# A change to a kernel

A Trainium2 kernel in Tile. Each change is traced through the code before it is run; then its result is given, and at the end why.

## The inputs

From the reference program:

~~~python
kernel_name = 'mk_seq_postln_d1_jaxref_r8_3449e5'
~~~

The reference program's inputs, by name, type and shape:

~~~text
L0_attn_x: float32 [2, 1024, 256]
L0_attn_Wq: float32 [256, 256]
L0_attn_Wk: float32 [256, 64]
L0_attn_Wv: float32 [256, 64]
L0_attn_Wo: float32 [256, 256]
L0_ffn_router_w: float32 [8, 256]
L0_ffn_gate_up_proj: float32 [8, 256, 1024]
L0_ffn_down_proj: float32 [8, 512, 256]
L0_ffn_shared_gate_w: float32 [256, 512]
L0_ffn_shared_up_w: float32 [256, 512]
L0_ffn_shared_down_w: float32 [512, 256]
~~~

## The kernel

This version passes the check below.

~~~python
from contextlib import ExitStack
import concourse.bass as bass
import concourse.tile as tile
from concourse import mybir
from concourse.bass import ts
from concourse.masks import make_identity
from concourse._compat import with_exitstack
F32 = mybir.dt.float32
AF = mybir.ActivationFunctionType
ALU = mybir.AluOpType
AX = mybir.AxisListType
PSUM = bass.MemoryType.PSUM
P = 128
N_HEAD = 16
N_KV = 4
REP = N_HEAD // N_KV
HD = 16
PAD = 32
EPS = 1e-5
LOWEST = -3.4e38
MASKED = -3.0e38
def alibi_slopes():
    start = 2.0 ** (-(2.0 ** (-(4 - 3))))
    return [start * start**i for i in range(N_KV)]
@with_exitstack
def attn_moe_postln_kernel(
    ctx: ExitStack,
    tc: tile.TileContext,
    x: bass.AP,
    Wq: bass.AP,
    Wk: bass.AP,
    Wv: bass.AP,
    Wo: bass.AP,
    router_w: bass.AP,
    gate_up: bass.AP,
    down: bass.AP,
    sh_gate: bass.AP,
    sh_up: bass.AP,
    sh_down: bass.AP,
    out: bass.AP,
):
    nc = tc.nc
    B, T, C = x.shape
    E, _, F2 = gate_up.shape
    FF = F2 // 2
    KC = C // P
    FC = FF // P
    QT = T // P
    NTT = B * QT
    TB = 512
    TPB = TB // P
    scale = 1.0 / HD**0.5
    x_t = x.flatten_outer_dims().rearrange("(n p) c -> p n c", p=P)
    out_t = out.flatten_outer_dims().rearrange("(n p) c -> p n c", p=P)
    const = ctx.enter_context(tc.tile_pool(name="const", bufs=1))
    wpool = ctx.enter_context(tc.tile_pool(name="experts", bufs=2))
    stat = ctx.enter_context(tc.tile_pool(name="stat", bufs=4))
    xs = const.tile([P, NTT, C], F32, tag="xs", name="xs")
    wq_raw = const.tile([P, KC, C], F32, tag="wq_raw", name="wq_raw")
    wk_raw = const.tile([P, KC, N_KV * HD], F32, tag="wk_raw", name="wk_raw")
    wv_sb = const.tile([P, KC, N_KV * HD], F32, tag="wv", name="wv_sb")
    wo_pad = const.tile([P, REP, C], F32, tag="wo_pad", name="wo_pad")
    rw_raw = const.tile([E, C], F32, tag="rw_raw", name="rw_raw")
    nc.sync.dma_start(out=xs[:, 0:4, :], in_=x_t[:, 0:4, :])
    nc.scalar.dma_start(out=wk_raw, in_=Wk.rearrange("(c p) n -> p c n", p=P))
    nc.scalar.dma_start(out=wv_sb, in_=Wv.rearrange("(c p) n -> p c n", p=P))
    nc.scalar.dma_start(out=wq_raw, in_=Wq.rearrange("(c p) n -> p c n", p=P))
    for i in range(4, NTT, 4):
        nc.sync.dma_start(out=xs[:, i : i + 4, :], in_=x_t[:, i : i + 4, :])
    nc.gpsimd.memset(wo_pad, 0.0)
    for g in range(N_KV):
        nc.sync.dma_start(
            out=wo_pad[g * PAD : g * PAD + HD, :, :],
            in_=Wo[g * REP * HD : (g + 1) * REP * HD, :].rearrange("(r d) n -> d r n", d=HD),
        )
    nc.sync.dma_start(out=rw_raw, in_=router_w)
    def load_expert(e):
        wgu = wpool.tile([P, KC, F2], F32, tag="wgu", name=f"wgu_{e}")
        wd = wpool.tile([P, FC, C], F32, tag="wd", name=f"wd_{e}")
        if e < 0:
            nc.sync.dma_start(out=wgu[:, :, :FF], in_=sh_gate.rearrange("(c p) f -> p c f", p=P))
            nc.sync.dma_start(out=wgu[:, :, FF:], in_=sh_up.rearrange("(c p) f -> p c f", p=P))
            nc.sync.dma_start(out=wd, in_=sh_down.rearrange("(c p) n -> p c n", p=P))
        else:
            nc.sync.dma_start(out=wgu, in_=gate_up[e].rearrange("(c p) f -> p c f", p=P))
            nc.sync.dma_start(out=wd, in_=down[e].rearrange("(c p) n -> p c n", p=P))
        return wgu, wd
    weights = {e: load_expert(e) for e in (-1, 0)}
    ident = const.tile([P, P], F32, tag="ident", name="ident")
    make_identity(nc, ident)
    neg_half = const.tile([P, 1], F32, tag="neg_half", name="neg_half")
    nc.gpsimd.memset(neg_half, -0.5)
    wq_pad = const.tile([P, KC, N_HEAD, PAD], F32, tag="wq_pad", name="wq_pad")
    wk_pad = const.tile([P, KC, N_KV, REP, PAD], F32, tag="wk_pad", name="wk_pad")
    nc.gpsimd.memset(wk_pad, 0.0)
    nc.gpsimd.memset(wq_pad, 0.0)
    for c in range(KC):
        nc.vector.tensor_copy(
            wk_pad[:, c, :, :, 0:HD],
            wk_raw[:, c, :]
            .rearrange("p (g d) -> p g d", d=HD)
            .unsqueeze(2)
            .broadcast_to([P, N_KV, REP, HD]),
        )
        nc.vector.tensor_copy(
            wq_pad[:, c, :, 0:HD], wq_raw[:, c, :].rearrange("p (h d) -> p h d", d=HD)
        )
    bias = const.tile([P, N_KV, T], F32, tag="bias", name="bias")
    for g, slope in enumerate(alibi_slopes()):
        nc.gpsimd.iota(
            bias[:, g, :],
            [[1, T]],
            base=-(T - P),
            channel_multiplier=-1,
            allow_small_or_imprecise_dtypes=True,
        )
        nc.vector.tensor_scalar_mul(bias[:, g, :], bias[:, g, :], slope)
        nc.gpsimd.affine_select(
            out=bias[:, g, :],
            in_=bias[:, g, :],
            pattern=[[-1, T]],
            compare_op=ALU.is_ge,
            fill=MASKED,
            base=T - P,
            channel_multiplier=1,
        )
    sel = const.tile([E, E, P], F32, tag="sel", name="sel")
    nc.gpsimd.memset(sel, 1.0)
    nc.gpsimd.affine_select(
        out=sel,
        in_=sel,
        pattern=[[-1, E], [0, P]],
        compare_op=ALU.is_equal,
        fill=0.0,
        base=0,
        channel_multiplier=1,
    )
    iota_e = const.tile([P, E], F32, tag="iota_e", name="iota_e")
    nc.gpsimd.iota(
        iota_e, [[1, E]], base=0, channel_multiplier=0, allow_small_or_imprecise_dtypes=True
    )
    x1T = const.tile([P, KC, NTT * P], F32, tag="x1T", name="x1T")
    rwT = const.tile([P, KC, E], F32, tag="rwT", name="rwT")
    logits = const.tile([P, NTT, E], F32, tag="logits", name="logits")
    scT = const.tile([E, NTT * P], F32, tag="scT", name="scT")
    def layernorm(t):
        st = stat.tile([P, nc.vector.BN_STATS_DIM], F32, tag="bn", name="bn")
        mv = stat.tile([P, nc.vector.BN_AGGR_DIM], F32, tag="mv", name="mv")
        rstd = stat.tile([P, 1], F32, tag="rstd", name="rstd")
        nc.vector.bn_stats(st, t)
        nc.vector.bn_aggr(mv, st)
        nc.vector.tensor_scalar_add(rstd, mv[:, 1:2], EPS)
        nc.gpsimd.tensor_tensor(rstd, rstd, neg_half, ALU.pow)
        nc.vector.tensor_scalar(t, t, mv[:, 0:1], rstd, ALU.subtract, ALU.mult)
    with (
        tc.tile_pool(name="xT", bufs=1) as xTp,
        tc.tile_pool(name="qk", bufs=1) as qkp,
        tc.tile_pool(name="vp", bufs=2) as vp,
        tc.tile_pool(name="prob", bufs=2) as pp,
        tc.tile_pool(name="probT", bufs=4) as ptp,
        tc.tile_pool(name="y", bufs=2) as yp,
        tc.tile_pool(name="ps_s", bufs=2, space=PSUM) as ps_s,
        tc.tile_pool(name="ps_t", bufs=2, space=PSUM) as ps_t,
        tc.tile_pool(name="ps_y", bufs=1, space=PSUM) as ps_y,
        tc.tile_pool(name="ps_m", bufs=1, space=PSUM) as ps_m,
    ):
        rps = ps_m.tile([P, KC, E], F32, tag="m", name="rps")
        for c in range(KC):
            nc.tensor.transpose(rps[:, c, :], rw_raw[:, ts(c, P)], ident[:E, :E])
        nc.vector.tensor_copy(rwT, rps)
        for b in range(B):
            xT = xTp.tile([P, KC, T], F32, tag="xT", name=f"xT_{b}")
            for c in range(KC):
                for i in range(0, QT, 4):
                    tp = ps_t.tile([P, 4, P], F32, tag="t", name="xtp")
                    for j in range(4):
                        nc.tensor.transpose(tp[:, j, :], xs[:, b * QT + i + j, ts(c, P)], ident)
                    nc.any.tensor_copy(
                        out=xT[:, c, i * P : (i + 4) * P], in_=tp.rearrange("p a b -> p (a b)")
                    )
            qT, kT = [], []
            for g in range(N_KV):
                kTg = qkp.tile([P, T], F32, tag=f"kT{g}", name=f"kT{g}_{b}")
                qTg = qkp.tile([P, T], F32, tag=f"qT{g}", name=f"qT{g}_{b}")
                for i in range(0, T, 512):
                    for dst, w, s in (
                        (kTg, wk_pad[:, :, g].rearrange("p c r d -> p c (r d)"), None),
                        (
                            qTg,
                            wq_pad[:, :, g * REP : (g + 1) * REP].rearrange("p c r d -> p c (r d)"),
                            scale,
                        ),
                    ):
                        pj = ps_t.tile([P, 512], F32, tag="t", name="pj")
                        for c in range(KC):
                            nc.tensor.matmul(
                                pj,
                                lhsT=w[:, c, :],
                                rhs=xT[:, c, i : i + 512],
                                start=(c == 0),
                                stop=(c == KC - 1),
                            )
                        if s is None:
                            nc.vector.tensor_copy(dst[:, i : i + 512], pj)
                        else:
                            nc.scalar.activation(dst[:, i : i + 512], pj, AF.Copy, scale=s)
                qT.append(qTg)
                kT.append(kTg)
            v = vp.tile([P, QT, N_KV, PAD], F32, tag="v", name=f"v_{b}")
            nc.gpsimd.memset(v, 0.0)
            for i in range(QT):
                pv = ps_t.tile([P, N_KV, HD], F32, tag="t", name="pv")
                for c in range(KC):
                    nc.tensor.matmul(
                        pv.rearrange("p g d -> p (g d)"),
                        lhsT=xT[:, c, ts(i, P)],
                        rhs=wv_sb[:, c, :],
                        start=(c == 0),
                        stop=(c == KC - 1),
                    )
                nc.vector.tensor_copy(v[:, i, :, 0:HD], pv)
            for qt in range(QT):
                W = (qt + 1) * P
                tt = b * QT + qt
                sums = stat.tile([P, REP, N_KV], F32, tag="sums", name="sums")
                yT = ps_y.tile([P, REP, P], F32, tag="y", name="yT")
                for g in range(N_KV):
                    prob = pp.tile([P, REP, T], F32, tag="prob", name="prob")
                    mx = stat.tile([P, REP], F32, tag="mx", name="mx")
                    for r in range(REP):
                        rows = slice(r * PAD, (r + 1) * PAD)
                        s_ps = ps_s.tile([P, T], F32, tag="s", name="s_ps")
                        for k0 in range(0, W, 512):
                            k1 = min(W, k0 + 512)
                            nc.tensor.matmul(
                                s_ps[:, k0:k1],
                                lhsT=qT[g][rows, ts(qt, P)],
                                rhs=kT[g][rows, k0:k1],
                                start=True,
                                stop=True,
                            )
                        nc.vector.tensor_tensor_reduce(
                            out=prob[:, r, :W],
                            in0=s_ps[:, :W],
                            in1=bias[:, g, T - W : T],
                            scale=1.0,
                            scalar=LOWEST,
                            op0=ALU.add,
                            op1=ALU.max,
                            accum_out=mx[:, r : r + 1],
                        )
                    nmx = stat.tile([P, REP], F32, tag="nmx", name="nmx")
                    nc.vector.tensor_scalar_mul(nmx, mx, -1.0)
                    for r in range(REP):
                        nc.scalar.activation(
                            prob[:, r, :W],
                            prob[:, r, :W],
                            AF.Exp,
                            bias=nmx[:, r : r + 1],
                            accum_out=sums[:, r, g : g + 1],
                        )
                    for kt in range(qt + 1):
                        tp = ps_t.tile([P, REP, P], F32, tag="t", name="ptp")
                        for r in range(REP):
                            nc.tensor.transpose(tp[:, r, :], prob[:, r, ts(kt, P)], ident)
                        pT = ptp.tile([P, REP, P], F32, tag="pT", name="pT")
                        if kt % 2 == 0:
                            nc.scalar.copy(pT, tp)
                        else:
                            nc.vector.tensor_copy(pT, tp)
                        nc.tensor.matmul(
                            yT[g * PAD : (g + 1) * PAD].rearrange("p r q -> p (r q)"),
                            lhsT=v[:, kt, g, :],
                            rhs=pT.rearrange("p r q -> p (r q)"),
                            start=(kt == 0),
                            stop=(kt == qt),
                        )
                rs = stat.tile([P, REP, N_KV], F32, tag="rs", name="rs")
                nc.vector.reciprocal(rs, sums)
                rb = yp.tile([P, REP, N_KV, PAD], F32, tag="rb", name="rb")
                nc.vector.tensor_copy(rb, rs.unsqueeze(3).broadcast_to([P, REP, N_KV, PAD]))
                r_ps = ps_m.tile([P, REP, P], F32, tag="m", name="r_ps")
                for r in range(REP):
                    nc.tensor.matmul(
                        r_ps[:, r, :],
                        lhsT=rb[:, r].rearrange("p g d -> p (g d)"),
                        rhs=ident,
                        start=True,
                        stop=True,
                    )
                r_sb = yp.tile([P, REP, P], F32, tag="r_sb", name="r_sb")
                nc.scalar.copy(r_sb, r_ps)
                y_sb = yp.tile([P, REP, P], F32, tag="y_sb", name="y_sb")
                nc.vector.tensor_mul(y_sb, yT, r_sb)
                o_ps = ps_m.tile([P, C], F32, tag="m", name="o_ps")
                for r in range(REP):
                    nc.tensor.matmul(
                        o_ps,
                        lhsT=y_sb[:, r, :],
                        rhs=wo_pad[:, r, :],
                        start=(r == 0),
                        stop=(r == REP - 1),
                    )
                nc.vector.tensor_add(xs[:, tt, :], xs[:, tt, :], o_ps)
                layernorm(xs[:, tt, :])
                tp = ps_m.tile([P, KC, P], F32, tag="m", name="x1tp")
                for c in range(KC):
                    nc.tensor.transpose(tp[:, c, :], xs[:, tt, ts(c, P)], ident)
                nc.scalar.copy(x1T[:, :, ts(tt, P)], tp)
                lg = ps_m.tile([P, E], F32, tag="m", name="lg")
                for c in range(KC):
                    nc.tensor.matmul(
                        lg,
                        lhsT=x1T[:, c, ts(tt, P)],
                        rhs=rwT[:, c, :],
                        start=(c == 0),
                        stop=(c == KC - 1),
                    )
                nc.vector.tensor_copy(logits[:, tt, :], lg)
            lgb = logits[:, b * QT : (b + 1) * QT, :]
            full = [P, QT, E]
            top = stat.tile([P, QT], F32, tag="top", name="top")
            nc.vector.tensor_reduce(top, lgb, AX.X, ALU.max)
            cand = stat.tile(full, F32, tag="cand", name="cand")
            nc.vector.tensor_tensor(cand, lgb, top.unsqueeze(2).broadcast_to(full), ALU.is_equal)
            nc.vector.tensor_scalar_mul(cand, cand, -float(E))
            nc.vector.tensor_add(cand, cand, iota_e.unsqueeze(1).broadcast_to(full))
            first = stat.tile([P, QT], F32, tag="first", name="first")
            nc.vector.tensor_reduce(first, cand, AX.X, ALU.min)
            nc.vector.tensor_tensor(cand, cand, first.unsqueeze(2).broadcast_to(full), ALU.is_equal)
            sig = stat.tile([P, QT], F32, tag="sig", name="sig")
            nc.scalar.activation(sig, top, AF.Sigmoid)
            nc.vector.tensor_mul(cand, cand, sig.unsqueeze(2).broadcast_to(full))
            for i in range(0, QT, 4):
                tp = ps_m.tile([E, 4, P], F32, tag="m", name="sctp")
                for j in range(4):
                    nc.tensor.matmul(
                        tp[:, j, :], lhsT=cand[:, i + j, :], rhs=ident, start=True, stop=True
                    )
                t0 = (b * QT + i) * P
                nc.vector.tensor_copy(scT[:, t0 : t0 + 4 * P], tp.rearrange("e a b -> e (a b)"))
    with (
        tc.tile_pool(name="xr", bufs=2) as xrp,
        tc.tile_pool(name="h", bufs=2) as hp,
        tc.tile_pool(name="act", bufs=3) as actp,
        tc.tile_pool(name="ps_gu", bufs=2, space=PSUM) as ps_gu,
        tc.tile_pool(name="ps_b", bufs=1, space=PSUM) as ps_b,
        tc.tile_pool(name="ps_d", bufs=2, space=PSUM) as ps_d,
    ):
        for e in range(-1, E):
            if e not in weights:
                weights[e] = load_expert(e)
            wgu, wd = weights[e]
            for tb in range(NTT * P // TB):
                xin = x1T[:, :, ts(tb, TB)]
                if e >= 0:
                    sc_ps = ps_b.tile([P, TB], F32, tag="b", name="sc_ps")
                    nc.tensor.matmul(
                        sc_ps, lhsT=sel[:, e, :], rhs=scT[:, ts(tb, TB)], start=True, stop=True
                    )
                    xr = xrp.tile([P, KC, TB], F32, tag="xr", name="xr")
                    nc.vector.tensor_mul(
                        xr, xin, sc_ps.unsqueeze(1).broadcast_to([P, KC, TB])
                    )
                    xin = xr
                h = hp.tile([P, FC, TB], F32, tag="h", name="h")
                for f in range(FC):
                    gp = ps_gu.tile([P, TB], F32, tag="g", name="gp")
                    up = ps_gu.tile([P, TB], F32, tag="u", name="up")
                    for dst, off in ((gp, 0), (up, FF)):
                        for c in range(KC):
                            nc.tensor.matmul(
                                dst,
                                lhsT=wgu[:, c, off + f * P : off + (f + 1) * P],
                                rhs=xin[:, c, :],
                                start=(c == 0),
                                stop=(c == KC - 1),
                            )
                    sg = actp.tile([P, TB], F32, tag="sg", name="sg")
                    nc.scalar.activation(sg, gp, AF.Silu)
                    nc.vector.tensor_mul(h[:, f, :], sg, up)
                for i in range(0, TPB, 2):
                    dp = ps_d.tile([P, 2, C], F32, tag="d", name="dp")
                    for j in range(2):
                        for f in range(FC):
                            nc.tensor.matmul(
                                dp[:, j, :],
                                lhsT=h[:, f, ts(i + j, P)],
                                rhs=wd[:, f, :],
                                start=(f == 0),
                                stop=(f == FC - 1),
                            )
                    t0 = tb * TPB + i
                    nc.vector.tensor_add(xs[:, t0 : t0 + 2, :], xs[:, t0 : t0 + 2, :], dp)
                    if e == E - 1:
                        for j in range(2):
                            layernorm(xs[:, t0 + j, :])
                        nc.sync.dma_start(
                            out=out_t[:, t0 : t0 + 2, :], in_=xs[:, t0 : t0 + 2, :]
                        )
_INS = [
    "L0_attn_x",
    "L0_attn_Wq",
    "L0_attn_Wk",
    "L0_attn_Wv",
    "L0_attn_Wo",
    "L0_ffn_router_w",
    "L0_ffn_gate_up_proj",
    "L0_ffn_down_proj",
    "L0_ffn_shared_gate_w",
    "L0_ffn_shared_up_w",
    "L0_ffn_shared_down_w",
]
_OUTS = [((2, 1024, 256), "float32")]
def kernel(**inputs):
    import numpy as _np
    import concourse.bacc as _bacc
    import concourse.tile as _tile
    from concourse import mybir as _mybir
    from concourse.bass_utils import run_bass_kernel_spmd as _run
    nc = _bacc.Bacc("TRN2", target_bir_lowering=False, num_devices=1)
    arrays, args = {}, []
    for name in _INS:
        a = _np.ascontiguousarray(inputs[name])
        arrays[f"in_{name}_dram"] = a
        args.append(
            nc.dram_tensor(
                f"in_{name}_dram", a.shape, _mybir.dt.from_np(a.dtype), kind="ExternalInput"
            ).ap()
        )
    for i, (shape, dtype) in enumerate(_OUTS):
        dt = _mybir.dt.from_np(_np.dtype(dtype))
        args.append(nc.dram_tensor(f"out_{i}_dram", shape, dt, kind="ExternalOutput").ap())
    with _tile.TileContext(nc) as tc:
        attn_moe_postln_kernel(tc, *args)
    r = _run(nc, [arrays], core_ids=[0])
    got = tuple(r.results[0][f"out_{i}_dram"] for i in range(len(_OUTS)))
    return got[0]
~~~

## The check

Each version is built for the chip and then run in the instruction-level simulator with its race detector on. The run must end, and the outputs must be finite and agree with the reference within bounds. A version can fail by a data race, a semaphore race, a deadlock, NaN or inf, wrong values, a read of memory that it has not written, or a refusal by the build. The simulator fills memory that was never written with NaN and refuses most reads of bytes that still belong to an earlier tile. Tile gives a tile its slot at its first write; tiles of one tag take their slots in the order in which the code first writes them, while other ready work may be reordered; a deadlock over slots is found when the kernel is built. The race detector takes semaphore waits and drains, with what follows from them, as order. Queue order serves between TensorE's matmuls and transposes, except in the row-tile case below; on another engine it does not order a compute instruction's write after an earlier compute instruction's read, whatever the distance. It also counts as data races, when nothing orders them, two engines on one PSUM bank and 32-partition quadrant, reads included; two matmuls from different row tiles of one tiling mode into one bank and quadrant; and two Pool instructions in which different Q7 cores both read or both write the same 16 partitions, the cores being counted from each operand's start partition. A wait on an engine's compute instruction covers its earlier compute instructions. Most reads of SBUF or PSUM bytes last written under another tensor's name are refused, padding included.

## Change 1, to the kernel above

~~~diff
--- before.py
+++ after.py
@@ -16,8 +16,10 @@
 REP = N_HEAD // N_KV
 HD = 16
 PAD = 32
+ROW_POS = 0
+ROW_MAX = 1
+ROW_HEAD = 16
 EPS = 1e-5
-LOWEST = -3.4e38
 MASKED = -3.0e38
 def alibi_slopes():
     start = 2.0 ** (-(2.0 ** (-(4 - 3))))
@@ -49,6 +51,7 @@
     NTT = B * QT
     TB = 512
     TPB = TB // P
+    HALF = N_KV // 2
     scale = 1.0 / HD**0.5
     x_t = x.flatten_outer_dims().rearrange("(n p) c -> p n c", p=P)
     out_t = out.flatten_outer_dims().rearrange("(n p) c -> p n c", p=P)
@@ -59,20 +62,15 @@
     wq_raw = const.tile([P, KC, C], F32, tag="wq_raw", name="wq_raw")
     wk_raw = const.tile([P, KC, N_KV * HD], F32, tag="wk_raw", name="wk_raw")
     wv_sb = const.tile([P, KC, N_KV * HD], F32, tag="wv", name="wv_sb")
-    wo_pad = const.tile([P, REP, C], F32, tag="wo_pad", name="wo_pad")
+    wo_sb = const.tile([P, KC, C], F32, tag="wo", name="wo_sb")
     rw_raw = const.tile([E, C], F32, tag="rw_raw", name="rw_raw")
     nc.sync.dma_start(out=xs[:, 0:4, :], in_=x_t[:, 0:4, :])
     nc.scalar.dma_start(out=wk_raw, in_=Wk.rearrange("(c p) n -> p c n", p=P))
+    nc.scalar.dma_start(out=wq_raw, in_=Wq.rearrange("(c p) n -> p c n", p=P))
     nc.scalar.dma_start(out=wv_sb, in_=Wv.rearrange("(c p) n -> p c n", p=P))
-    nc.scalar.dma_start(out=wq_raw, in_=Wq.rearrange("(c p) n -> p c n", p=P))
     for i in range(4, NTT, 4):
         nc.sync.dma_start(out=xs[:, i : i + 4, :], in_=x_t[:, i : i + 4, :])
-    nc.gpsimd.memset(wo_pad, 0.0)
-    for g in range(N_KV):
-        nc.sync.dma_start(
-            out=wo_pad[g * PAD : g * PAD + HD, :, :],
-            in_=Wo[g * REP * HD : (g + 1) * REP * HD, :].rearrange("(r d) n -> d r n", d=HD),
-        )
+    nc.sync.dma_start(out=wo_sb, in_=Wo.rearrange("(c p) n -> p c n", p=P))
     nc.sync.dma_start(out=rw_raw, in_=router_w)
     def load_expert(e):
         wgu = wpool.tile([P, KC, F2], F32, tag="wgu", name=f"wgu_{e}")
@@ -90,40 +88,60 @@
     make_identity(nc, ident)
     neg_half = const.tile([P, 1], F32, tag="neg_half", name="neg_half")
     nc.gpsimd.memset(neg_half, -0.5)
-    wq_pad = const.tile([P, KC, N_HEAD, PAD], F32, tag="wq_pad", name="wq_pad")
-    wk_pad = const.tile([P, KC, N_KV, REP, PAD], F32, tag="wk_pad", name="wk_pad")
-    nc.gpsimd.memset(wk_pad, 0.0)
-    nc.gpsimd.memset(wq_pad, 0.0)
+    wq_pad = const.tile([P, KC, REP, N_KV, PAD], F32, tag="wq_pad", name="wq_pad")
+    wk_pad = const.tile([P, KC, N_KV, PAD], F32, tag="wk_pad", name="wk_pad")
+    nc.vector.memset(wk_pad, 0.0)
+    nc.vector.memset(wq_pad, 0.0)
     for c in range(KC):
         nc.vector.tensor_copy(
-            wk_pad[:, c, :, :, 0:HD],
-            wk_raw[:, c, :]
-            .rearrange("p (g d) -> p g d", d=HD)
-            .unsqueeze(2)
-            .broadcast_to([P, N_KV, REP, HD]),
+            wk_pad[:, c, :, ROW_HEAD : ROW_HEAD + HD],
+            wk_raw[:, c, :].rearrange("p (g d) -> p g d", d=HD),
         )
-        nc.vector.tensor_copy(
-            wq_pad[:, c, :, 0:HD], wq_raw[:, c, :].rearrange("p (h d) -> p h d", d=HD)
+        for g in range(N_KV):
+            nc.vector.tensor_scalar_mul(
+                wq_pad[:, c, :, g, ROW_HEAD : ROW_HEAD + HD],
+                wq_raw[:, c, g * REP * HD : (g + 1) * REP * HD].rearrange(
+                    "p (r d) -> p r d", d=HD
+                ),
+                scale,
+            )
+    rowsel = const.tile([P, 2], F32, tag="rowsel", name="rowsel")
+    qbias = const.tile([P, 1], F32, tag="qbias", name="qbias")
+    slopes = const.tile([P, N_KV], F32, tag="slopes", name="slopes")
+    nc.vector.tensor_reduce(rowsel[:, 0:1], ident[:, ROW_POS::PAD], AX.X, ALU.add)
+    nc.vector.tensor_reduce(rowsel[:, 1:2], ident[:, ROW_MAX::PAD], AX.X, ALU.add)
+    for g, slope in enumerate(alibi_slopes()):
+        nc.vector.tensor_scalar_mul(
+            slopes[:, g : g + 1], ident[:, g * PAD + ROW_POS : g * PAD + ROW_POS + 1], slope
         )
-    bias = const.tile([P, N_KV, T], F32, tag="bias", name="bias")
-    for g, slope in enumerate(alibi_slopes()):
-        nc.gpsimd.iota(
-            bias[:, g, :],
-            [[1, T]],
-            base=-(T - P),
-            channel_multiplier=-1,
-            allow_small_or_imprecise_dtypes=True,
-        )
-        nc.vector.tensor_scalar_mul(bias[:, g, :], bias[:, g, :], slope)
-        nc.gpsimd.affine_select(
-            out=bias[:, g, :],
-            in_=bias[:, g, :],
-            pattern=[[-1, T]],
-            compare_op=ALU.is_ge,
-            fill=MASKED,
-            base=T - P,
-            channel_multiplier=1,
-        )
+    nc.vector.tensor_reduce(qbias, slopes, AX.X, ALU.add)
+    kaug = const.tile([P, T], F32, tag="kaug", name="kaug")
+    nc.gpsimd.iota(
+        kaug, [[1, T]], base=0, channel_multiplier=0, allow_small_or_imprecise_dtypes=True
+    )
+    nc.vector.tensor_scalar(kaug, kaug, rowsel[:, 0:1], rowsel[:, 1:2], ALU.mult, ALU.add)
+    later = const.tile([P, P], F32, tag="later", name="later")
+    nc.gpsimd.memset(later, 0.0)
+    nc.gpsimd.affine_select(
+        out=later,
+        in_=later,
+        pattern=[[1, P]],
+        compare_op=ALU.is_ge,
+        fill=MASKED,
+        base=0,
+        channel_multiplier=-1,
+    )
+    mnegs = []
+    for i in range(2):
+        m = const.tile([P, REP, N_KV, PAD], F32, tag=f"mneg{i}", name=f"mneg{i}")
+        nc.gpsimd.memset(m, 0.0)
+        mnegs.append(m)
+    vs = []
+    for b in range(B):
+        v = const.tile([P, QT, N_KV, PAD], F32, tag=f"v{b}", name=f"v_{b}")
+        nc.gpsimd.memset(v, 0.0)
+        nc.gpsimd.memset(v[:, :, :, HD : HD + 1], 1.0)
+        vs.append(v)
     sel = const.tile([E, E, P], F32, tag="sel", name="sel")
     nc.gpsimd.memset(sel, 1.0)
     nc.gpsimd.affine_select(
@@ -154,169 +172,309 @@
         nc.vector.tensor_scalar(t, t, mv[:, 0:1], rstd, ALU.subtract, ALU.mult)
     with (
         tc.tile_pool(name="xT", bufs=1) as xTp,
-        tc.tile_pool(name="qk", bufs=1) as qkp,
-        tc.tile_pool(name="vp", bufs=2) as vp,
-        tc.tile_pool(name="prob", bufs=2) as pp,
-        tc.tile_pool(name="probT", bufs=4) as ptp,
+        tc.tile_pool(name="qk", bufs=2) as qkp,
+        tc.tile_pool(name="probT", bufs=3) as ptp,
+        tc.tile_pool(name="rowmax", bufs=2) as mp,
         tc.tile_pool(name="y", bufs=2) as yp,
-        tc.tile_pool(name="ps_s", bufs=2, space=PSUM) as ps_s,
-        tc.tile_pool(name="ps_t", bufs=2, space=PSUM) as ps_t,
+        tc.tile_pool(name="ps_st", bufs=3, space=PSUM) as ps_st,
         tc.tile_pool(name="ps_y", bufs=1, space=PSUM) as ps_y,
         tc.tile_pool(name="ps_m", bufs=1, space=PSUM) as ps_m,
+        tc.manual_schedule(engines={mybir.EngineType.PE}),
     ):
         rps = ps_m.tile([P, KC, E], F32, tag="m", name="rps")
         for c in range(KC):
             nc.tensor.transpose(rps[:, c, :], rw_raw[:, ts(c, P)], ident[:E, :E])
         nc.vector.tensor_copy(rwT, rps)
-        for b in range(B):
-            xT = xTp.tile([P, KC, T], F32, tag="xT", name=f"xT_{b}")
+        qT, kT, xT = {}, {}, {}
+        def do_xT(b, c, i):
+            if (c, i) == (0, 0):
+                xT[b] = xTp.tile([P, KC, T], F32, tag="xT", name=f"xT_{b}")
+            tp = ps_m.tile([P, 4, P], F32, tag="m", name="xtp")
+            for j in range(4):
+                nc.tensor.transpose(tp[:, j, :], xs[:, b * QT + i + j, ts(c, P)], ident)
+            nc.scalar.copy(xT[b][:, c, i * P : (i + 4) * P], tp.rearrange("p a b -> p (a b)"))
+        def project(b, w, i):
+            pj = ps_m.tile([P, 512], F32, tag="m", name="pj")
             for c in range(KC):
-                for i in range(0, QT, 4):
-                    tp = ps_t.tile([P, 4, P], F32, tag="t", name="xtp")
-                    for j in range(4):
-                        nc.tensor.transpose(tp[:, j, :], xs[:, b * QT + i + j, ts(c, P)], ident)
-                    nc.any.tensor_copy(
-                        out=xT[:, c, i * P : (i + 4) * P], in_=tp.rearrange("p a b -> p (a b)")
-                    )
-            qT, kT = [], []
-            for g in range(N_KV):
-                kTg = qkp.tile([P, T], F32, tag=f"kT{g}", name=f"kT{g}_{b}")
-                qTg = qkp.tile([P, T], F32, tag=f"qT{g}", name=f"qT{g}_{b}")
-                for i in range(0, T, 512):
-                    for dst, w, s in (
-                        (kTg, wk_pad[:, :, g].rearrange("p c r d -> p c (r d)"), None),
-                        (
-                            qTg,
-                            wq_pad[:, :, g * REP : (g + 1) * REP].rearrange("p c r d -> p c (r d)"),
-                            scale,
-                        ),
-                    ):
-                        pj = ps_t.tile([P, 512], F32, tag="t", name="pj")
-                        for c in range(KC):
-                            nc.tensor.matmul(
-                                pj,
-                                lhsT=w[:, c, :],
-                                rhs=xT[:, c, i : i + 512],
-                                start=(c == 0),
-                                stop=(c == KC - 1),
-                            )
-                        if s is None:
-                            nc.vector.tensor_copy(dst[:, i : i + 512], pj)
-                        else:
-                            nc.scalar.activation(dst[:, i : i + 512], pj, AF.Copy, scale=s)
-                qT.append(qTg)
-                kT.append(kTg)
-            v = vp.tile([P, QT, N_KV, PAD], F32, tag="v", name=f"v_{b}")
-            nc.gpsimd.memset(v, 0.0)
-            for i in range(QT):
-                pv = ps_t.tile([P, N_KV, HD], F32, tag="t", name="pv")
+                nc.tensor.matmul(
+                    pj,
+                    lhsT=w(c),
+                    rhs=xT[b][:, c, i : i + 512],
+                    start=(c == 0),
+                    stop=(c == KC - 1),
+                )
+            return pj
+        def do_k(b, i):
+            if i == 0:
+                kT[b] = qkp.tile([P, T], F32, tag="kT", name=f"kT_{b}")
+            pj = project(b, lambda c: wk_pad[:, c].rearrange("p g d -> p (g d)"), i)
+            nc.vector.tensor_add(kT[b][:, i : i + 512], pj, kaug[:, i : i + 512])
+        def do_q(b, r, i):
+            if (r, i) == (0, 0):
+                qT[b] = qkp.tile([P, REP, T], F32, tag="qT", name=f"qT_{b}")
+            pj = project(b, lambda c: wq_pad[:, c, r].rearrange("p g d -> p (g d)"), i)
+            nc.scalar.activation(qT[b][:, r, i : i + 512], pj, AF.Identity, bias=qbias)
+        def do_v(b, i):
+            pv = ps_m.tile([P, 4, N_KV, HD], F32, tag="m", name="pv")
+            for j in range(4):
                 for c in range(KC):
                     nc.tensor.matmul(
-                        pv.rearrange("p g d -> p (g d)"),
-                        lhsT=xT[:, c, ts(i, P)],
+                        pv[:, j].rearrange("p g d -> p (g d)"),
+                        lhsT=xT[b][:, c, ts(i + j, P)],
                         rhs=wv_sb[:, c, :],
                         start=(c == 0),
                         stop=(c == KC - 1),
                     )
-                nc.vector.tensor_copy(v[:, i, :, 0:HD], pv)
-            for qt in range(QT):
-                W = (qt + 1) * P
-                tt = b * QT + qt
-                sums = stat.tile([P, REP, N_KV], F32, tag="sums", name="sums")
-                yT = ps_y.tile([P, REP, P], F32, tag="y", name="yT")
-                for g in range(N_KV):
-                    prob = pp.tile([P, REP, T], F32, tag="prob", name="prob")
-                    mx = stat.tile([P, REP], F32, tag="mx", name="mx")
-                    for r in range(REP):
-                        rows = slice(r * PAD, (r + 1) * PAD)
-                        s_ps = ps_s.tile([P, T], F32, tag="s", name="s_ps")
-                        for k0 in range(0, W, 512):
-                            k1 = min(W, k0 + 512)
-                            nc.tensor.matmul(
-                                s_ps[:, k0:k1],
-                                lhsT=qT[g][rows, ts(qt, P)],
-                                rhs=kT[g][rows, k0:k1],
-                                start=True,
-                                stop=True,
-                            )
-                        nc.vector.tensor_tensor_reduce(
-                            out=prob[:, r, :W],
-                            in0=s_ps[:, :W],
-                            in1=bias[:, g, T - W : T],
-                            scale=1.0,
-                            scalar=LOWEST,
-                            op0=ALU.add,
-                            op1=ALU.max,
-                            accum_out=mx[:, r : r + 1],
-                        )
-                    nmx = stat.tile([P, REP], F32, tag="nmx", name="nmx")
-                    nc.vector.tensor_scalar_mul(nmx, mx, -1.0)
-                    for r in range(REP):
-                        nc.scalar.activation(
-                            prob[:, r, :W],
-                            prob[:, r, :W],
-                            AF.Exp,
-                            bias=nmx[:, r : r + 1],
-                            accum_out=sums[:, r, g : g + 1],
-                        )
-                    for kt in range(qt + 1):
-                        tp = ps_t.tile([P, REP, P], F32, tag="t", name="ptp")
-                        for r in range(REP):
-                            nc.tensor.transpose(tp[:, r, :], prob[:, r, ts(kt, P)], ident)
-                        pT = ptp.tile([P, REP, P], F32, tag="pT", name="pT")
-                        if kt % 2 == 0:
-                            nc.scalar.copy(pT, tp)
-                        else:
-                            nc.vector.tensor_copy(pT, tp)
-                        nc.tensor.matmul(
-                            yT[g * PAD : (g + 1) * PAD].rearrange("p r q -> p (r q)"),
-                            lhsT=v[:, kt, g, :],
-                            rhs=pT.rearrange("p r q -> p (r q)"),
-                            start=(kt == 0),
-                            stop=(kt == qt),
-                        )
-                rs = stat.tile([P, REP, N_KV], F32, tag="rs", name="rs")
-                nc.vector.reciprocal(rs, sums)
-                rb = yp.tile([P, REP, N_KV, PAD], F32, tag="rb", name="rb")
-                nc.vector.tensor_copy(rb, rs.unsqueeze(3).broadcast_to([P, REP, N_KV, PAD]))
-                r_ps = ps_m.tile([P, REP, P], F32, tag="m", name="r_ps")
+            nc.vector.tensor_copy(vs[b][:, i : i + 4, :, 0:HD], pv)
+        def projections(b):
+            for i in range(0, QT, 4):
+                for c in range(KC):
+                    yield lambda c=c, i=i: do_xT(b, c, i)
+            for i in range(0, T, 512):
+                yield lambda i=i: do_k(b, i)
                 for r in range(REP):
-                    nc.tensor.matmul(
-                        r_ps[:, r, :],
-                        lhsT=rb[:, r].rearrange("p g d -> p (g d)"),
-                        rhs=ident,
-                        start=True,
-                        stop=True,
-                    )
-                r_sb = yp.tile([P, REP, P], F32, tag="r_sb", name="r_sb")
-                nc.scalar.copy(r_sb, r_ps)
-                y_sb = yp.tile([P, REP, P], F32, tag="y_sb", name="y_sb")
-                nc.vector.tensor_mul(y_sb, yT, r_sb)
-                o_ps = ps_m.tile([P, C], F32, tag="m", name="o_ps")
-                for r in range(REP):
-                    nc.tensor.matmul(
-                        o_ps,
-                        lhsT=y_sb[:, r, :],
-                        rhs=wo_pad[:, r, :],
-                        start=(r == 0),
-                        stop=(r == REP - 1),
-                    )
-                nc.vector.tensor_add(xs[:, tt, :], xs[:, tt, :], o_ps)
-                layernorm(xs[:, tt, :])
-                tp = ps_m.tile([P, KC, P], F32, tag="m", name="x1tp")
-                for c in range(KC):
-                    nc.tensor.transpose(tp[:, c, :], xs[:, tt, ts(c, P)], ident)
-                nc.scalar.copy(x1T[:, :, ts(tt, P)], tp)
-                lg = ps_m.tile([P, E], F32, tag="m", name="lg")
-                for c in range(KC):
-                    nc.tensor.matmul(
-                        lg,
-                        lhsT=x1T[:, c, ts(tt, P)],
-                        rhs=rwT[:, c, :],
-                        start=(c == 0),
-                        stop=(c == KC - 1),
-                    )
-                nc.vector.tensor_copy(logits[:, tt, :], lg)
+                    yield lambda r=r, i=i: do_q(b, r, i)
+            for i in range(0, QT, 4):
+                yield lambda i=i: do_v(b, i)
+        rowmax = {}
+        def s_bursts(b, qt):
+            W = (qt + 1) * P
+            n = 1 if W <= 512 else 2
+            w = W // n
+            for r in range(REP):
+                for ch in range(n):
+                    for h in range(2):
+                        yield b, qt, r, ch, n, w, h
+        def start_s(burst):
+            b, qt, r, ch, n, w, h = burst
+            if (r, ch, h) == (0, 0, 0):
+                diag = mp.tile([P, REP, N_KV, P], F32, tag="diag", name="diag")
+                past = mp.tile([P, 2, REP, N_KV], F32, tag="past", name="past")
+                rowmax[b, qt] = diag, past
+            sp = ps_st.tile([P, HALF, 512], F32, tag="st", name="s_ps")
+            mms = [
+                lambda j=j: nc.tensor.matmul(
+                    sp[:, j, :w],
+                    lhsT=qT[b][(h * HALF + j) * PAD : (h * HALF + j + 1) * PAD, r, ts(qt, P)],
+                    rhs=kT[b][(h * HALF + j) * PAD : (h * HALF + j + 1) * PAD, ch * w : (ch + 1) * w],
+                    start=True,
+                    stop=True,
+                )
+                for j in range(HALF)
+            ]
+            return sp, mms
+        def end_s(burst, sp):
+            b, qt, r, ch, n, w, h = burst
+            diag, past = rowmax[b, qt]
+            gs = slice(h * HALF, (h + 1) * HALF)
+            before = w - P if ch == n - 1 else w
+            if before:
+                nc.vector.tensor_reduce(
+                    past[:, ch, r, gs], sp[:, :, :before], AX.X, ALU.max, negate=True
+                )
+            if ch == n - 1:
+                nc.scalar.copy(diag[:, r, gs, :], sp[:, :, before:w])
+                if (r, h) == (REP - 1, 1):
+                    row_maxima(b, qt)
+        qS = {}
+        def row_maxima(b, qt):
+            diag, past = rowmax.pop((b, qt))
+            nc.gpsimd.affine_select(
+                out=diag,
+                in_=diag,
+                pattern=[[0, REP * N_KV], [-1, P]],
+                compare_op=ALU.is_ge,
+                fill=MASKED,
+                base=0,
+                channel_multiplier=1,
+            )
+            dm = mp.tile([P, REP, N_KV], F32, tag="dm", name="dm", bufs=6)
+            nc.vector.tensor_reduce(dm, diag, AX.X, ALU.max, negate=True)
+            parts = [past[:, ch] for ch in range(0 if qt == 0 else 1 if qt < 4 else 2)]
+            for p in parts:
+                nc.vector.tensor_tensor(dm, dm, p, ALU.min)
+            rowmax[b, qt] = dm
+        def spread_maxima(b, qt):
+            mneg = mnegs[qt % 2]
+            nc.vector.tensor_copy(mneg[:, :, :, ROW_MAX], rowmax.pop((b, qt)))
+            mT = ps_m.tile([P, REP, P], F32, tag="m", name="mT")
+            for r in range(REP):
+                nc.tensor.transpose(mT[:, r, :], mneg[:, r].rearrange("p g d -> p (g d)"), ident)
+            q = mp.tile([P, REP, P], F32, tag="qS", name="qS")
+            nc.vector.tensor_add(q, qT[b][:, :, ts(qt, P)], mT)
+            qS[b, qt] = q
+        probs, yTs = {}, {}
+        def start_t(b, qt, kt, h):
+            tp = ps_st.tile([P, HALF, 512], F32, tag="st", name="t_ps")
+            mms = [
+                lambda j=j: nc.tensor.matmul(
+                    tp[:, j, :],
+                    lhsT=kT[b][(h * HALF + j) * PAD : (h * HALF + j + 1) * PAD, ts(kt, P)],
+                    rhs=qS[b, qt][
+                        (h * HALF + j) * PAD : (h * HALF + j + 1) * PAD
+                    ].rearrange("p r q -> p (r q)"),
+                    start=True,
+                    stop=True,
+                )
+                for j in range(HALF)
+            ]
+            return tp, mms
+        def end_t(b, qt, kt, h, tp):
+            if (b, qt, kt) not in probs:
+                probs[b, qt, kt] = ptp.tile([P, N_KV, 512], F32, tag="pT", name="pT")
+            p = probs[b, qt, kt][:, h * HALF : (h + 1) * HALF, :]
+            if kt == qt:
+                nc.vector.tensor_tensor(
+                    p.rearrange("p g (r q) -> p (g r) q", q=P),
+                    tp.rearrange("p g (r q) -> p (g r) q", q=P),
+                    later.unsqueeze(1).broadcast_to([P, HALF * REP, P]),
+                    ALU.add,
+                )
+                nc.scalar.activation(p, p, AF.Exp)
+            else:
+                nc.scalar.activation(p, tp, AF.Exp)
+        def product(b, qt, kt):
+            p = probs.pop((b, qt, kt))
+            if kt == 0:
+                yTs[b, qt] = ps_y.tile([P, 512], F32, tag="y", name="yT")
+            for g in range(N_KV):
+                nc.tensor.matmul(
+                    yTs[b, qt][g * PAD : (g + 1) * PAD],
+                    lhsT=vs[b][:, kt, g, :],
+                    rhs=p[:, g, :],
+                    start=(kt == 0),
+                    stop=(kt == qt),
+                )
+        def finish(b, qt):
+            tt = b * QT + qt
+            y_raw = yp.tile([P, REP, P], F32, tag="y_raw", name="y_raw")
+            y_n = yp.tile([P, N_KV, REP, HD], F32, tag="y_n", name="y_n")
+            y_nT = yp.tile([P, KC, P], F32, tag="y_nT", name="y_nT")
+            nc.scalar.copy(y_raw.rearrange("p r q -> p (r q)"), yTs.pop((b, qt)))
+            yield
+            yq = ps_m.tile([P, REP, N_KV, PAD], F32, tag="m", name="yq")
+            for r in range(REP):
+                nc.tensor.transpose(yq[:, r].rearrange("p g d -> p (g d)"), y_raw[:, r, :], ident)
+            rs = stat.tile([P, REP, N_KV], F32, tag="rs", name="rs")
+            nc.vector.reciprocal(rs, yq[:, :, :, HD])
+            nc.vector.tensor_mul(
+                y_n.rearrange("p g r d -> p r g d"),
+                yq[:, :, :, 0:HD],
+                rs.unsqueeze(3).broadcast_to([P, REP, N_KV, HD]),
+            )
+            yield
+            tp = ps_m.tile([P, KC, P], F32, tag="m", name="ytp")
+            for c in range(KC):
+                nc.tensor.transpose(
+                    tp[:, c, :], y_n.rearrange("p g r d -> p (g r d)")[:, ts(c, P)], ident
+                )
+            nc.scalar.copy(y_nT, tp)
+            yield
+            o_ps = ps_m.tile([P, C], F32, tag="m", name="o_ps")
+            for c in range(KC):
+                nc.tensor.matmul(
+                    o_ps, lhsT=y_nT[:, c, :], rhs=wo_sb[:, c, :], start=(c == 0), stop=(c == KC - 1)
+                )
+            nc.vector.tensor_add(xs[:, tt, :], xs[:, tt, :], o_ps)
+            layernorm(xs[:, tt, :])
+            yield
+            yield
+            tp = ps_m.tile([P, KC, P], F32, tag="m", name="x1tp")
+            for c in range(KC):
+                nc.tensor.transpose(tp[:, c, :], xs[:, tt, ts(c, P)], ident)
+            nc.scalar.copy(x1T[:, :, ts(tt, P)], tp)
+            yield
+            lg = ps_m.tile([P, E], F32, tag="m", name="lg")
+            for c in range(KC):
+                nc.tensor.matmul(
+                    lg,
+                    lhsT=x1T[:, c, ts(tt, P)],
+                    rhs=rwT[:, c, :],
+                    start=(c == 0),
+                    stop=(c == KC - 1),
+                )
+            nc.vector.tensor_copy(logits[:, tt, :], lg)
+        steps = [(b, qt, kt) for b in range(B) for qt in range(QT) for kt in range(qt + 1)]
+        first = {}
+        for n, (b, qt, kt) in enumerate(steps):
+            first.setdefault((b, qt), n)
+        queue, due = [], []
+        for b, qt in first:
+            for burst in s_bursts(b, qt):
+                queue.append(burst)
+                due.append(first[b, qt] - 4)
+        def run(bursts):
+            for starts in zip(*[m for _, m in bursts]):
+                for mm in starts:
+                    mm()
+        def alone():
+            burst = queue.pop(0)
+            due.pop(0)
+            sp, mms = start_s(burst)
+            for mm in mms:
+                mm()
+            end_s(burst, sp)
+        for piece in projections(0):
+            piece()
+        while due and due[0] <= 0:
+            alone()
+        fill = list(projections(1))
+        posts = []
+        maxima = {}
+        keys = list(first)
+        for n, (b, qt, kt) in enumerate(steps):
+            if n == 0:
+                spread_maxima(b, qt)
+            nxt = keys[keys.index((b, qt)) + 1] if (b, qt) != keys[-1] else None
+            want = 0
+            for k, d in enumerate(due):
+                want = max(want, -(-(k + 1) // max(1, d - n + 1)))
+            for h in range(2):
+                pair = None
+                if want:
+                    burst = queue.pop(0)
+                    due.pop(0)
+                    want -= 1
+                    pair = burst, *start_s(burst)
+                th = 1 - pair[0][-1] if pair else h
+                if pair and h == 1:
+                    th = [x for x in range(2) if x != done][0]
+                done = th
+                tp, mms = start_t(b, qt, kt, th)
+                if pair:
+                    for mm in pair[2]:
+                        mm()
+                for mm in mms:
+                    mm()
+                if pair:
+                    end_s(pair[0], pair[1])
+                end_t(b, qt, kt, th, tp)
+            while want > 0:
+                alone()
+                want -= 1
+            if n:
+                pb, pq, pk = steps[n - 1]
+                product(pb, pq, pk)
+                if pk == pq:
+                    posts.append(finish(pb, pq))
+            for p in list(posts):
+                try:
+                    next(p)
+                except StopIteration:
+                    posts.remove(p)
+            if fill and b == 0 and n >= 4:
+                fill.pop(0)()
+            if nxt and n + 1 == first[nxt]:
+                spread_maxima(*nxt)
+        product(*steps[-1])
+        posts.append(finish(B - 1, QT - 1))
+        while posts:
+            for p in list(posts):
+                try:
+                    next(p)
+                except StopIteration:
+                    posts.remove(p)
+        for b in range(B):
             lgb = logits[:, b * QT : (b + 1) * QT, :]
             full = [P, QT, E]
             top = stat.tile([P, QT], F32, tag="top", name="top")
@@ -325,9 +483,11 @@
             nc.vector.tensor_tensor(cand, lgb, top.unsqueeze(2).broadcast_to(full), ALU.is_equal)
             nc.vector.tensor_scalar_mul(cand, cand, -float(E))
             nc.vector.tensor_add(cand, cand, iota_e.unsqueeze(1).broadcast_to(full))
-            first = stat.tile([P, QT], F32, tag="first", name="first")
-            nc.vector.tensor_reduce(first, cand, AX.X, ALU.min)
-            nc.vector.tensor_tensor(cand, cand, first.unsqueeze(2).broadcast_to(full), ALU.is_equal)
+            first_e = stat.tile([P, QT], F32, tag="first", name="first")
+            nc.vector.tensor_reduce(first_e, cand, AX.X, ALU.min)
+            nc.vector.tensor_tensor(
+                cand, cand, first_e.unsqueeze(2).broadcast_to(full), ALU.is_equal
+            )
             sig = stat.tile([P, QT], F32, tag="sig", name="sig")
             nc.scalar.activation(sig, top, AF.Sigmoid)
             nc.vector.tensor_mul(cand, cand, sig.unsqueeze(2).broadcast_to(full))
~~~

### Trace

1. Inventory, in diff order.
- Constants: `ROW_POS`, `ROW_MAX`, `ROW_HEAD`, `HALF` are new and `LOWEST` goes.
- `wo_pad` becomes `wo_sb` [P,KC,C].
- `wq_pad` and `wk_pad` get new layouts and Vector memsets.
- `bias` gives way to `rowsel`, `slopes`, `qbias`, `kaug`, `later`, `mneg0/1`, `v0/v1`.
- Pools: qk bufs=2, probT 3, `rowmax`, PSUM `st` 3, `y` 1, `m` 1, and `manual_schedule` for PE.
- The batch body becomes S bursts, `row_maxima`, `spread_maxima`, `start_t/end_t`, `product`, the `finish` generators and a pacing loop.
- Routing moves to the end with `first_e`.

2. PSUM: `st` is [P,2,512] fp32 = 2 banks x 3 = 6, plus `y` 1 and `m` 1, giving 8. `finish` and projection tiles are at most 2 KiB each ([P,4,128], [P,4,4,32]). It fits exactly.

3. SBUF, shared parts left out. The old first phase had bias 16, wo_pad 4, wk_pad 4, qk 32, vp 8, prob 64/2=2x8... that prob figure needs care: [P,4,1024] is 16 KiB x 2 = 32 KiB. With probT 8 and y 12 the old total is 116 KiB. New: wo 2, wk_pad 1, kaug 4, later 0.5, mneg 4, v 8, qk (4+16)x2=40, probT 24, rowmax 16+4+about 1, y 8, total about 113 KiB. The space shrinks.

4. Do the augmented rows give the same scores? `wk_pad[..., 16:32]` holds the head, so rows g*32+16..31 of kT are k. `rowsel[:,0]` is 1 at partitions 0, 32, 64, 96 and `rowsel[:,1]` at 1, 33, 65, 97. `kaug` is therefore the position in row 0, ones in row 1 and zero elsewhere. `slopes[:,g]` is nonzero at partition 32g only, so `qbias` puts slope_g in row 0 of group g. S = scale*q.k + slope*k. The old bias was slope*(k-q); the missing term is constant along a row and cancels in the softmax. Magnitudes near 720 cost about 3e-5 in fp32, small for the output.

5. Head order: `wq_pad[:, c, :, g]` takes columns (g*4+r)*16, head g*REP+r. `y_n` is (g r d), so `wo_sb` uses Wo in natural rows. Consistent.

6. Row maxima. qt=0: W=128, before=0, `past` unwritten and `parts` empty. qt=3: w=512, before=384, past[:,0] written, one part. qt=4: n=2, w=320; ch0 before=320, ch1 before=192, diag columns 192:320; two parts. qt=7: w=512, ch1 before=384. Every r and `gs` half is written before the last burst calls `row_maxima`. Each read of `past` has its writer.

7. Masks. `diag`: p-k>=0 keeps, partition is the query. `later`: q-k>=0 keeps 0, partition is the key; otherwise -3e38 is added and Exp gives 0. Negated maxima combined with min give -max. `diag` has three free dims against a two-dim pattern of 16x128; the element counts agree, and the builder's handling is not printed.

8. `mneg` column 1 transposes to row g*32+1, which meets kT's ones row, so T = S - max. Its other columns are zero from the memset. All kT and qT partitions are written by 128-column projections.

9. Sums: `v[..., 16]` is 1.0, and `do_v` writes only 0:16, so yT row g*32+16 is the sum and `yq[:, :, :, HD]` reads it. Both Pool memsets of `v` start at partition 0, so each core keeps its own partitions.

10. Are row tiles kept apart? In `start_s` and `start_t`, row tile h*2+j writes bank j of its own slot, so two row tiles never share a bank in a tile. Slot reuse waits for the readers, and each `end_s`/`end_t` reads both banks, covering both matmuls. `product` uses K=128 with a 32-column tile per g; on trn2 the Trainium skill's PSUM page has `first_mm` clear bank x written quadrants, so the four starts at kt=0 do not disturb each other.

11. `end_s` has Vector reduce and Scalar copy on the same banks. Reads against reads collide too, but Tile serializes same-bank pairs of two engines within a tensor. No unordered pair remains.

12. Pacing. Can `want` be 1? Then h=0 with a burst of h 0 sets th=1, and the second trip with no pair takes th=h=1 again, leaving half 0 of `pT` unwritten. Cumulative bursts and dues: 32@2, 48@6, 64@11, 80@17, 96@24, 104@32, 112@33, 120@35, 128@38, 144@42, 160@47, 176@53, 192@60. 24 are done at the start.
   n=0..3 want 4 (28, 32, 36, 40).
   n=4..17 want 3 (n=4: max(8/3, 24/8) gives 3; n=16: 20/9 gives 3), reaching 82.
   n=18: 62/25 gives 3; threes continue through n=30 (42/18), n=36 (40/18) and n=40 (44/21), reaching 154 after n=41.
   n=42: 38/19=2, reaching 156; n=43: 36/18=2; exactly 2 until n=60 at 192, then 0.
   `want` is never 1. Odd values leave an extra `alone`, after which parity flips: the first burst has h=1, th=0, and the second trip takes 1. Both halves are covered.

13. Are batch 1 projections ready? `fill` has 4+10+2=16 pieces at n=4..19; burst 97 comes at n=22. `xT` bufs=1 is rewritten after all batch 0 projections. Closed.

14. Slots with PE in code order. `st`: a burst plus a T tile, read before the next pair. `pT`: step n and n-1, of 3. `m`: each tile's readers precede the next first write. `yT`: `finish` copies it right after the last product. `qS`: the next one is made a step early, 2 slots. `dm`: (1,0)..(1,3) exist by n=33 and the first spread of them is n=35, so 4 of 6. `mneg` reuse waits for transposes two qt back. All waits point backwards in the code.

15. Does `spread_maxima` find a finished `dm`? Dues are first-4 and all due bursts are issued by then; the spread is at first-1. For (0,0) and (0,1), bursts ran before n=0.

16. Operands: Pool touches `diag` in SBUF, never PSUM. `y_n` permuted output has three free dims, one PSUM input. `qbias` is [P,1]. Matmul outputs are at most 512 columns. The code of `manual_schedule` is not printed.

17. Weighing: no fault follows from the printed lines. The riskiest new access is the read of both halves of `pT` in `product`, closed by the `th` choice together with `want` never equalling 1. What remains is builder acceptance of the pattern shape and PE ordering, and small rounding near router ties. The forecast is a pass.

Verdict before the run: it passes the check (chance of passing: 85 in 100).

### Result

The version passed the check. It also gave the right result on a Trainium2 chip.

## Why change 1 passed

A near version deadlocked:

~~~text
DeadlockException: Deadlock detected!
Tile wgu_1_3580 (needed by I-3582, InstDMACopy from kernel.py::83) is waiting for a slot of tag 'wgu' of pool 'experts' (bufs=2); all of that tag's slots are held by wgu_-1_79, wgu_0_84.
Tile wd_1_3581 (needed by I-3583, InstDMACopy from kernel.py::84) is waiting for a slot of tag 'wd' of pool 'experts' (bufs=2); all of that tag's slots are held by wd_-1_80, wd_0_85.
Tile past_1766 (needed by I-1773, InstTensorReduce from kernel.py::261) is waiting for a slot of tag 'past' (without tag= or offset=, a tile's tag is its name) of pool 'rowmax' (bufs=2); all of that tag's slots are held by past_1583, past_1673.
[cut]
~~~

From that version to this one (the hunks that bear on the fault; 2 others are left out):

~~~diff
--- before.py
+++ after.py
@@ -264,8 +275,9 @@
             if ch == n - 1:
                 nc.scalar.copy(diag[:, r, gs, :], sp[:, :, before:w])
+                if (r, h) == (REP - 1, 1):
+                    row_maxima(b, qt)
         qS = {}
         def row_maxima(b, qt):
             diag, past = rowmax.pop((b, qt))
-            mneg = mnegs[qt % 2]
             nc.gpsimd.affine_select(
                 out=diag,
@@ -277,15 +289,13 @@
                 channel_multiplier=1,
             )
-            dm = stat.tile([P, REP, N_KV], F32, tag="dm", name="dm")
+            dm = mp.tile([P, REP, N_KV], F32, tag="dm", name="dm", bufs=6)
             nc.vector.tensor_reduce(dm, diag, AX.X, ALU.max, negate=True)
             parts = [past[:, ch] for ch in range(0 if qt == 0 else 1 if qt < 4 else 2)]
-            for p in parts[:-1]:
+            for p in parts:
                 nc.vector.tensor_tensor(dm, dm, p, ALU.min)
-            if parts:
-                nc.vector.tensor_tensor(mneg[:, :, :, ROW_MAX], dm, parts[-1], ALU.min)
-            else:
-                nc.vector.tensor_copy(mneg[:, :, :, ROW_MAX], dm)
-            return mneg
-        def spread_maxima(b, qt, mneg):
+            rowmax[b, qt] = dm
+        def spread_maxima(b, qt):
+            mneg = mnegs[qt % 2]
+            nc.vector.tensor_copy(mneg[:, :, :, ROW_MAX], rowmax.pop((b, qt)))
             mT = ps_m.tile([P, REP, P], F32, tag="m", name="mT")
             for r in range(REP):
@@ -416,5 +425,5 @@
         for n, (b, qt, kt) in enumerate(steps):
             if n == 0:
-                spread_maxima(b, qt, row_maxima(b, qt))
+                spread_maxima(b, qt)
             nxt = keys[keys.index((b, qt)) + 1] if (b, qt) != keys[-1] else None
             want = 0
@@ -457,5 +466,5 @@
                 fill.pop(0)()
             if nxt and n + 1 == first[nxt]:
-                spread_maxima(*nxt, row_maxima(*nxt))
+                spread_maxima(*nxt)
         product(*steps[-1])
         posts.append(finish(B - 1, QT - 1))
~~~

The easiest place to break was the life of `past` and `diag`, two slots each, because S bursts run well ahead of `spread_maxima`. Tile reports a deadlock when a slot's release depends on work behind the instruction waiting for it.

Here `end_s` calls `row_maxima(b, qt)` right after the last burst. Its last read of `past` writes only `dm`, in its own six slots. `past` is therefore freed by work that needs no later TensorE instruction. After the initial Pool memset, only `spread_maxima` writes `mnegs[qt % 2]`.

The near version wrote `mneg` inside `row_maxima`, called one step before use. Recounting `want`, 127 bursts are issued after n=32, and the first burst of (1,4), the 129th, comes at n=33. Its `past` needs the slot of (1,2). That slot's reader wrote `mnegs[0]`, which had to wait for the transposes of `spread_maxima(1, 0)`, issued at the end of n=35. With PE under `manual_schedule`, those stand behind bursts whose `st` slots wait for the blocked reduce.

The message names `past_1766` waiting and `past_1583` and `past_1673` holding. Likely these are (1,4), (1,2) and (1,3), whose starts lie eight bursts apart. The `wgu_1` and `wd_1` waits likely only follow, since the expert phase comes later. The slot rule comes from the message, the cycle from the code.

The trace in hindsight. The forecast was right. Step 14 came nearest: it checked `st`, `pT`, `m`, `yT`, `qS`, `dm` and `mneg`, and its count of four live `dm` tiles out of six recounts correctly. It never named `past`, the tile on which the near version's message shows the wait, or `diag`, which has the same two slots and the same reader function, so "All waits point backwards in the code" holds but was not shown for them. Step 12's counts recount correctly: 154 after n=41, 192 after n=60, `want` never 1. It guards a real but different risk. The result settles step 7's doubt about the two-dim pattern on `diag` and step 16's about `manual_schedule`.

To carry over. When work is issued ahead under a fixed engine order, check for every rotating tile that its last reader needs nothing issued later on that engine, including through the buffer that the reader writes.
